# A change to a kernel

A Trainium2 kernel in raw Bass. Each change is traced through the code before it is run; then its result is given, and at the end why.

## The inputs

The reference program's inputs, by name, type and shape:

~~~text
x: float32 [32, 128, 2048]
itok_B_1_7: int32 [32]
itok_B_1_14: int32 [32]
L0_cond_weight: float32 [2048, 2048]
L0_cond_bias: float32 [2048]
L0_cond_lora_a_weights: float32 [8, 16, 2048]
L0_cond_lora_b_weights: float32 [8, 2048, 16]
L0_cond_scaling_factors: float32 [8]
L1_cond_weight: float32 [16, 2048, 2048]
~~~

## The kernel

This version passes the check below. Parts that the changes do not touch are left out, as marked.

~~~python
from contextlib import ExitStack
import concourse.bass as bass
from concourse import mybir
F32 = mybir.dt.float32
F32R = mybir.dt.float32r
I32 = mybir.dt.int32
ALU = mybir.AluOpType
P = 128
NB = 32
T = 16
HT = 8
G = 4
NG = 2
NQ = 8
NA = 8
RANK = 16
NW = 16
C1 = 4
PART = (1, 0, 3, 2)
NU = 8
K = 7
NRAW = 8
NS = 6
NOST = 4
IDS = 5 * NB + 3
STEP = 2048.0
WARM = 10
MM = 0.2267
STEP_US = 48 * MM
LEAD = 13.0
XS_AHEAD = 6.0
X_ROLE = {"b11": (0, 0), "b12": (0, 1), "b21": (1, 0), "b22": (1, 1)}
W_ROLE = {"a11": (0, 0), "a12": (0, 1), "a21": (1, 0), "a22": (1, 1)}
X_PLAIN = (("x", 0, 0), ("x", 1, 0), ("x", 0, 0), ("t", 0), ("x", 1, 1), ("x", 1, 1), ("t", 1))
X_ADDED = {2: (0, 1), 3: (1, 1), 4: (0, 1), 6: (1, 0)}
X_SAVED = {2: 0, 3: 1}
W_PLAIN = (("w", 0, 0), ("w", 0, 1), ("s", 0), ("s", 1), ("s", 2), ("s", 3), ("w", 1, 1))
UNIT = (1, 0, -1, 0, 1, 0, 1)
ORDER = [(0, 0), (0, 1), (1, 0), (1, 1)] + [(g, n) for g in range(NG) for n in range(2, K)]
GRP, NUM = zip(*ORDER)
POS = {gn: q for q, gn in enumerate(ORDER)}
SLOT = ({"X": 0, "Y": 1, "Q": 2, "Z": 1}, {"P": 1, "X": 2, "Y": 2, "Q": 0, "Z": 1})
TARGET = (("X", "Y", "Q", "X", "X", "Z", "X"), ("P", "Y", "Q", "X", "X", "Z", "X"))
STORES = {(0, "Y"): 1, (1, "P"): 2, (0, "Z"): 3, (1, "Z"): 4, (0, "X"): 1, (1, "Q"): 2, (1, "Y"): 1, (0, "Q"): 2, (1, "X"): 3}
FREE_BEHIND = {(1, "P"): (0, "Y"), (0, "Q"): (1, "Y"), (1, "Q"): (0, "X"), (0, "Z"): (1, "P"), (1, "Z"): (0, "Z")}
HOME = {"Y": (0, 0), "Z": (0, 1), "X": (1, 0), "Q": (1, 1)}
MADE_OF = ((1, 0), (1, 1), (0, 0), (0, 1))
MADE = ((1, "m1", 0), (2, "m2", 3))
MADE_AT = (10.0, 22.0, 34.0, 46.0, 58.0, 70.0, 130.0, 146.0)
ADD_FROM = (116.0, 196.0, 396.0)
ADD_EVERY = (10.0, 10.0, 8.0)
class Eight:
    t = ("b11", "b21", "b11", "b21", "b12", "b22", "b12", "b22")
    w = ("a11", "a12", "a21", "a22", "a11", "a12", "a21", "a22")
    blk = (None, 0, None, 2, None, 1, None, 3)
    new_t = (0, 1, 4, 5)
    fresh = (0, 2, 4, 6)
    turn = (0, 2, 4, 6)
    first = (1, 3, 5, 7)
    last = {0: 1, 2: 3, 1: 5, 3: 7}
    x_need = ("b11", "b21", "b12", "b22")
    x_done = (("b11", 0), ("b21", 1), ("b12", 4), ("b22", 5))
    w_need = ("a11", "a12", "a21", "a22")
    w_done = (("a11", 4), ("a12", 5), ("a21", 6), ("a22", 7))
class Seven:
    t = ("b11", "b21", "b11", "b11", "b12", "b22", "b21")
    w = ("a11", "a12", "a11", "a21", "a11", "a12", "a22")
    blk = (0, 0, 1, 3, 3, 1, 2)
    new_t = (0, 1, 2, 3, 4, 5, 6)
    fresh = (0, 1, 3)
    turn = (0, 1, 2, 3, 4, 5, 6)
    first = (0, 2, 3, 6)
    last = {0: 1, 1: 5, 3: 4, 2: 6}
    x_need = ("b11", "b12", "b22", "b21")
    x_done = (("b11", 3), ("b12", 4), ("b22", 5), ("b21", 6))
    w_need = ("a21", "a22", "a11", "a12")
    w_done = (("a21", 3), ("a11", 4), ("a12", 5), ("a22", 6))
PLAIN = (0,)
FORM = [Eight if q in PLAIN else Seven for q in range(NG * K)]
STEPS = [(q, i) for q in range(NG * K) for i in range(len(FORM[q].t))]
NSTEP = len(STEPS)
BEGIN = [STEPS.index((q, 0)) for q in range(NG * K)]
TILES = [(role, h) for role in FORM[POS[0, 2]].w_need for h in range(2)]
def last_step(q, blk):
    return BEGIN[q] + FORM[q].last[blk]
def evicts(s):
    q, i = STEPS[s]
    return FORM[q].blk[i] is not None
def place_steps():
    sets, x_slot, x_step, prior_ev, prior_x = [], [], [], [], []
    side = slot = 1
    for s, (q, i) in enumerate(STEPS):
        form = FORM[q]
        side ^= i in form.turn
        sets.append(side)
        before = [u for u in range(s) if sets[u] == side]
        prior_ev.append(before[-1] if i in form.turn and before else None)
        if i in form.new_t:
            slot ^= 1
            x_slot.append(slot)
            x_step.append(s)
            users = [u for u in range(s) if x_slot[u] == slot]
            prior_x.append(users[-1] if users else None)
        else:
            x_slot.append(x_slot[s - 2])
            x_step.append(x_step[s - 2])
            prior_x.append(None)
    if sets[-1] == 0:
        sets = [1 - k for k in sets]
    if x_slot[-1] == 0:
        x_slot = [1 - k for k in x_slot]
    return sets, x_slot, x_step, prior_ev, prior_x
SETS, X_SLOT, X_STEP, PRIOR_EV, PRIOR_X = place_steps()
def place_tiles(needs, dones):
    slots, freed = [dict(zip(needs[0], range(4)))], [{}]
    for q in range(1, NG * K):
        was = dones[q - 1]
        slots.append({role: slots[-1][old] for role, (old, _) in zip(needs[q], was)})
        freed.append({role: (old, BEGIN[q - 1] + i) for role, (old, i) in zip(needs[q], was)})
    return slots, freed
XS, X_FREED = place_tiles([f.x_need for f in FORM], [f.x_done for f in FORM])
WS, W_FREED = place_tiles([f.w_need for f in FORM], [f.w_done for f in FORM])
def plan_blocks():
    blocks = []
    for s in range(NSTEP):
        for ot in range(4):
            blocks.append(("W", s, ot))
            if (s, ot) == (NSTEP - 5, 3):
                blocks += [("LA", 0, 0), ("LA", 0, 1)]
            if s == NSTEP - 1 and ot in (0, 1):
                blocks += [("LB", 0, 4 * ot + i) for i in range(4)]
    late = {0: {(1, 1): [8, 9], (1, 2): [10], (2, 0): [11], (2, 1): [12], (3, 0): [13], (3, 1): [14], (4, 0): [15]},
            2: {(1, 2): [8], (2, 2): [9], (3, 2): [10], (4, 1): [11], (4, 2): [12], (5, 2): [13], (6, 2): [14],
                (7, 2): [15]}}
    for q in range(NQ):
        for kc in range(C1):
            for u in range(NU):
                for j in range(3):
                    blocks.append(("S", q, kc, u, j))
                    if q == kc == 0:
                        blocks += [("LB", 0, ot) for ot in late[0].get((u, j), [])]
                    if q + 1 == NQ:
                        continue
                    if kc == 0 and (u, j) in (((0, 2), (5, 2)) if q else ((2, 2), (6, 2))):
                        blocks.append(("LA", q + 1, u // 4))
                    if kc == 1 and j == 2:
                        blocks.append(("LB", q + 1, u))
                    if kc == 2:
                        blocks += [("LB", q + 1, ot) for ot in late[2].get((u, j), [])]
    return blocks
def cost_of(b):
    if b[0] == "S":
        return (12 if b[4] == 0 else 6) * MM
    return {"W": 12 * MM, "LA": 2.1, "LB": 0.24}[b[0]]
def program(nc, xt, x1, a0, w0, w1, bt, bias, ids, scal, eye, out):
    blocks = plan_blocks()
    at = {b: n for n, b in enumerate(blocks)}
    ts, te, now = [], [], 0.0
    for b in blocks:
        ts.append(now)
        now += cost_of(b)
        te.append(now)
    end1 = te[at["W", NSTEP - 1, 3]]
    def t_of(s):
        if s < 0:
            return s * STEP_US
        return ts[at["W", s, 0]] if s < NSTEP else end1 + (s - NSTEP) * STEP_US
    def ev_key(s, ot):
        return te[at["W", s, ot if s == NSTEP - 1 else 3]] + 0.4 + 0.1 * ot
    def made_key(p):
        return MADE_AT[p]
    def add_key(n, p):
        return ADD_FROM[n - 1] + ADD_EVERY[n - 1] * p
    def s_slot(b):
        return (3 * b[3] + b[4]) % NS
    def yadd_key(q, ot):
        key = te[at["LB", q, ot]] + 0.3
        if q == 0 and ot >= HT:
            key = max(key, end1 + (7.4 if ot < 12 else 17.0) + 0.2 * ot)
        return key
    def first_free(n):
        if n < 4:
            return max(s for s in range(NSTEP) if X_SLOT[s] == n // 2)
        return max(w for w in range(2 * NSTEP) if w % 3 == n - 4) // 2
    splits = []
    for s, (q, i) in enumerate(STEPS):
        for h in range(2):
            key = t_of(s) + (24 * h - 48) * MM + (3.2 if FORM[q] is Seven and (i, h) == (4, 0) else 0.25)
            splits.append((key - (6.0 if s == 0 else 0.0), "W", (s, h)))
        if X_STEP[s] == s:
            for c in range(2):
                splits.append((t_of(s - 1) + 0.2 + 1.6 * c - (6.0 if s == 0 else 0.0), "T", (s, c)))
    weights = [b for b in blocks if b[0] == "S"]
    for n, b in enumerate(weights):
        if n >= NS:
            m = n - NS
            prior = weights[m + 1] if b[4] == 1 else weights[m]
            free = te[at[prior]]
        else:
            free = te[at["W", first_free(n), 3]]
        key = end1 + 0.2 + 1.5 * (n - 2) if 2 <= n < NS else free + 0.2
        splits.append((max(key, ts[at[b]] - LEAD), "S", b[1:]))
    for q in range(NQ):
        for b in range(G):
            for half in range(2):
                if q == 0 and half == 0:
                    key = te[at["LB", 0, 7]] + 3.2 + 1.2 * b
                elif q == 0:
                    for part in range(2):
                        key = yadd_key(0, 11 + 4 * part) + 1.0 + 1.0 * b
                        splits.append((key, "Y", (0, 1, b, part)))
                    continue
                else:
                    key = te[at["S", q - 1, C1 - 1, 7 if half else 3, 2]] + (1.0 if half else 0.5) + 4.0 * b
                splits.append((key, "Y", (q, half, b, 2)))
        for half in range(2):
            for pair in range(2):
                if q == 0:
                    key = t_of(NSTEP - 2) + 3.0 + pair if half == 0 else te[at["LB", 0, 7]] + 5.0 + 3.6 * pair
                elif half == 0:
                    key = ts[at["S", q - 1, 1, 0, 0]] - 10.0 + 4.0 * pair
                else:
                    key = te[at["LB", q, 7]] + 0.5 + 2.0 * pair
                splits.append((key, "BS", (q, half, pair)))
    splits.sort(key=lambda t: (t[0], t[1], t[2]))
    number = {(kind, *index): n for n, (_, kind, index) in enumerate(splits)}
    split_key = {(kind, *index): key for key, kind, index in splits}
    def lo_key(*what):
        return split_key[what] + 1.2
    loads = []
    for q in range(NG * K):
        n = NUM[q]
        for role in X_ROLE:
            for c in range(2):
                if q == 0:
                    key = -30.0 + {"b11": 1.5, "b21": 6.0, "b12": 16.0, "b22": 18.0}[role] + 1.2 * c
                else:
                    key = lo_key("T", X_FREED[q][role][1], c) + 1.5
                loads.append((key, "x", (q, role, c)))
                if n in X_SAVED:
                    loads.append((key + 22.0, "xsave", (q, role, c)))
        for role in W_ROLE:
            for h in range(2):
                if q == 0:
                    key = -30.0 + {"a11": 1.0, "a12": 4.0, "a21": 10.0, "a22": 13.0}[role] + 1.2 * h
                else:
                    key = lo_key("W", W_FREED[q][role][1], h) + 1.5
                loads.append((key, "w", (q, role, h)))
    for p in range(8):
        for i in range(4):
            loads.append((made_key(p) - 12.0 + 0.1 * i, "made", (p, i)))
        for n in range(2):
            loads.append((made_key(p) + 3.0 + 3.0 * n, "keep", (p, n)))
            loads.append((add_key(n + 1, 0) - 44.0 + 4.0 * p, "base", (n + 1, p)))
    tile_no = [None] * NRAW
    free_at = []
    for role in ("a21", "a11", "a12", "a22"):
        for h in range(2):
            step = BEGIN[-1] + dict(FORM[-1].w_done)[role]
            free_at.append((WS[NG * K - 1][role] * 2 + h, lo_key("W", step, h) + 1.0, ("W", step, h)))
    free_at = {k: (key, what) for k, key, what in free_at}
    raw_user = {k: what for k, (_, what) in free_at.items()}
    free_at = {k: key for k, (key, _) in free_at.items()}
    raw_of, raw_prior, raw_fill, fills = {}, {}, {}, [0] * NRAW
    for key, kind, index in splits:
        if kind not in ("S", "BS"):
            continue
        what = (kind, *index)
        k = min(free_at, key=lambda i: free_at[i])
        raw_of[what], raw_prior[what] = k, raw_user[k]
        fills[k] += 32 if kind == "BS" else 16
        raw_fill[what] = fills[k]
        loads.append((free_at[k], "raw", what))
        raw_user[k], free_at[k] = what, key + 1.5
    adds, sums = [], []
    for q in range(NG * K):
        n, s0 = NUM[q], BEGIN[q]
        for role in ("a11", "a22"):
            for h in range(2):
                if UNIT[n]:
                    if q == 0:
                        key = {"a11": -28.0, "a22": 0.0}[role] + 4.0 * h
                    else:
                        key = lo_key("W", W_FREED[q][role][1], h) + 11.0
                    adds.append((key, "unit", (q, role, h)))
        if n in X_ADDED:
            for role in X_ROLE:
                for c in range(2):
                    adds.append((lo_key("T", X_FREED[q][role][1], c) + 10.5, "acc", (q, role, c)))
        if FORM[q] is Eight:
            continue
        for h in range(2):
            adds.append((t_of(s0 - 2 + h) + 0.3, "s1", (q, h)))
            adds.append((t_of(s0 + h) + 0.3, "s2", (q, h)))
            adds.append((t_of(s0 + 2) + 0.3 + 2.5 * h, "s4", (q, h)))
            adds.append((t_of(s0 + 3) + 0.3 + 2.5 * h, "s3", (q, h)))
        for c in range(2):
            sums.append((t_of(s0 - 1) + 6.0 + 0.1 * c, "t3", (q, c)))
            sums.append((t_of(s0 - 1) + 8.3 if c == 0 else t_of(s0) + 6.5, "t2", (q, c)))
            sums.append((t_of(s0) + 8.0 + 0.1 * c, "t4", (q, c)))
            sums.append((t_of(s0 + 1) + 8.0 + 0.1 * c, "t1", (q, c)))
    for g in range(NG):
        q3 = POS[g, 3]
        z_at = {0: (q3, 3), 1: (q3 + 1, 2), 3: (q3 + 1, 3), 2: (q3 + 1, 4)}
        if FORM[q3] is Eight:
            z_at = {0: (q3, 4), 2: (q3, 6), 1: (q3, 7), 3: (q3 + 1, 2)}
        w_at = {0: (q3 + 2, 2), 2: (q3 + 2, 3), 3: (q3 + 2, 4), 1: (q3 + 3, 2)}
        for blk in range(4):
            for oh in range(2):
                for name, (q, i) in (("z", z_at[blk]), ("w", w_at[blk])):
                    sums.append((t_of(BEGIN[q] + i) + 8.3 + 0.1 * oh, name, (g, blk, oh)))
    for p in range(8):
        for n in range(2):
            adds.append((made_key(p) + 3.0 * n, MADE[n][1], (p,)))
        for n in range(1, 4):
            adds.append((add_key(n, p), "more", (n, p)))
    for key, kind, index in splits:
        if kind == "S" and index[2] // 2 == PART[index[1]]:
            adds.append((key - 1.0, "eye", index))
    adds.sort(key=lambda t: (t[0], t[1], t[2]))
    pool_no, count = {}, 0
    for _, kind, index in adds:
        if kind not in ("acc", "more"):
            count += 1
            pool_no[(kind, *index)] = count
    sums.sort()
    sum_no = {(kind, *index): i + 1 for i, (_, kind, index) in enumerate(sums)}
    fast, slow = [], []
    for s, (q, i) in enumerate(STEPS):
        if evicts(s):
            for ot in range(4):
                (fast if NUM[q] in (0, 2) and i in FORM[q].first else slow).append((ev_key(s, ot), s, ot))
    fast.sort()
    slow.sort()
    ev_no = {(s, ot): i + 1 for rows in (fast, slow) for i, (_, s, ot) in enumerate(rows)}
    by_copy = {(s, ot) for _, s, ot in fast}
    def out_no(q, kc, b):
        return (q * C1 + kc) * G + b
    for g in range(NG):
        for name, n in (("Y", 1), ("Z", 5), ("X", 6), ("Q", 4)):
            for blk in range(4):
                key = ev_key(last_step(POS[g, n], blk), 3) + 1.2
                if name == "Q":
                    key = max(k for k, kind, index in sums if kind == "w" and index[:2] == (g, blk)) + 3.0
                if name == "Z":
                    key = t_of(BEGIN[POS[g, 6]]) + (3.0 + 5.0 * blk if g == 0 else 1.5 * (0, 2, 3, 1)[blk] - 7.0)
                if (g, name) == (0, "X") and blk:
                    key = t_of(BEGIN[POS[1, 2]]) + {1: 5.0, 3: 16.0, 2: 30.0}[blk]
                loads.append((key, "store", (g, name, blk)))
    for blk in range(4):
        loads.append((ev_key(last_step(POS[1, 0], blk), 3) + 6.0, "store", (1, "P", blk)))
        loads.append((t_of(BEGIN[POS[1, 3]] + (-1, 1, 5, 2)[blk]), "back", (blk,)))
    la_key = ev_key(last_step(NG * K - 2, 2), 3) + 6.0
    for q in range(NQ):
        if q == 0:
            loads += [(la_key + kh, "la", (0, kh)) for kh in range(2)]
            for b in range(G):
                loads.append((la_key - XS_AHEAD, "xs", (0, 0, b)))
                loads.append((t_of(BEGIN[-1]) - 3.0, "xs", (0, 1, b)))
                loads.append((t_of(BEGIN[-1] + 3) + 5.0, "y", (0, 0, 2, b)))
                loads.append((ev_key(NSTEP - 2, 3) + 7.0, "y", (0, 1, 0, b)))
                loads.append((ev_key(NSTEP - 1, 3) + 3.0, "y", (0, 1, 1, b)))
        else:
            begin = ts[at["S", q - 1, 0, 0, 0]]
            first = te[at["LA", q - 1, 0]] + 45.0 if q > 1 else te[at["LA", 0, 0]] + 6.0
# ... lines 366 to 383 left out
    loads.sort(key=lambda t: (t[0], t[1], t[2]))
    with ExitStack() as ctx:
        def sem(name):
            return ctx.enter_context(nc.semaphore(name))
        def sb(name, shape, dt=F32, where=ctx):
            return where.enter_context(nc.sbuf_tensor(name, shape, dt))
# ... lines 390 to 427 left out
        bank = [ctx.enter_context(nc.psum_tensor(f"acc{i}", [P, 512], F32)) for i in range(8)]
# ... lines 429 to 452 left out
        s_lo = sem("s_lo")
        s_mm = sem("s_mm")
        s_copy = sem("s_copy")
        s_ev = sem("s_ev")
# ... lines 457 to 464 left out
        w_sums = nc.dram_tensor("w_sums", (4, 2, 2, 2, P, 1024), F32).ap()
        x_sums = nc.dram_tensor("x_sums", (NG, 2, 2, 2, 2, P, 1024), F32).ap()
        x_part = nc.dram_tensor("x_part", (4, P, 2048), F32).ap()
        y0 = nc.dram_tensor("y0", (NB, 2, P, 1024), F32).ap()
# ... lines 469 to 479 left out
        def x_tile(q, role, c):
            return xb[:, XS[q][role], c, :]
        def w_tile(q, role, h):
            return wb[:, WS[q][role], h, :]
        def x_ready(eng, q, role, c):
            if (q, role) in added_no:
                eng.wait_ge(s_xa[XS[q][role]][c], added_no[q, role])
            else:
                eng.wait_ge(s_xb[XS[q][role]][c], 16 * (q + 1))
        def x_saved(eng, q, role, c):
            if (q, role) in saved_no:
                eng.wait_ge(s_xv[XS[q][role]][c], saved_no[q, role])
        def w_loaded(eng, q, role, h):
            eng.wait_ge(s_wb[WS[q][role]][h], 16 * (q + 1))
        def w_ready(eng, q, role, h):
            if ("unit", q, role, h) in pool_no:
                eng.wait_ge(s_pool, pool_no["unit", q, role, h])
            else:
                w_loaded(eng, q, role, h)
        def ev_done(eng, s, ot):
            eng.wait_ge(s_copy if (s, ot) in by_copy else s_ev, ev_no[s, ot])
        def stored(eng, g, name, blk):
            eng.wait_ge(s_y0[SLOT[g][name]][blk], 16 * STORES[g, name])
        def free_slot(eng, g, name, blk):
            if (g, name) in FREE_BEHIND:
                stored(eng, *FREE_BEHIND[g, name], blk)
        def blk_view(slot, blk):
            return acc[:, slot, blk, :].rearrange("p (b m) -> p b m", b=G)
        def tile_view(slot, blk, ot):
            return blk_view(slot, blk)[:, :, P * ot:P * ot + P]
        def made_tile(p, i):
            c = (4 * (p % 2) + i) * 1024
            return acc[:, 2].rearrange("p k n -> p (k n)")[:, c:c + 1024]
        def made_loaded(eng, p, i):
            eng.wait_ge(s_ml[p % 2][i], 16 * (p // 2 + 1))
        def made_kept(eng, p, n):
            eng.wait_ge(s_mv[p % 2][n], 16 * (p // 2 + 1))
        def sum_stored(eng, n, p):
            if n == 0:
                made_kept(eng, p, 0)
            else:
                eng.wait_ge(s_more[p], 16 * n)
        def w_part(big_o, big_k, p):
            role, h = TILES[p]
            o, k = W_ROLE[role]
            return w0[2 * big_o + o, 2 * big_k + k, h]
        def w_sum(n, p):
            role, h = TILES[p]
            o, k = W_ROLE[role]
            return w_sums[n, o, k, h]
        def bank_at(s, ot):
            return bank[4 * SETS[s] + ot]
        def by_batch(t):
            return t[:].rearrange("p (b n) -> p b n", b=G)
        def lb_bank(q, ot):
            if ot < 8:
                return ot % 4
            return 4 + (ot % 4 if q else ot % 3)
        def la_bank(q):
            return bank[7] if q else bank[3]
        def acca_of(q, b):
            return la_bank(q)[32 * b:32 * b + 32, P * b:P * b + P]
        def s_bank(kc, b):
            return bank[4 * (kc % 2) + b]
        def x_half(q, kh, b):
            return ystage[:, 1, b, :] if (q, kh) == (0, 1) else xst[:, b, :]
        def load_order(eng, what, q):
            top = (NB, NW, NA, 2)[what]
            lo, hi = (G * q, G * q + G) if what < 3 else (q, q + 1)
            _, values = nc.values_load_multi_w_load_instructions(
                order_i[0:1, what, lo:hi], engines=[eng.engine], min_val=0, max_val=top - 1)
            return values
        def load_flags(eng, what, top):
            _, values = nc.values_load_multi_w_load_instructions(
                order_i[0:1, what, 0:NQ], engines=[eng.engine], min_val=0, max_val=top)
            return values
# ... lines 556 to 574 left out
        scalar_tasks, vector_tasks = [], []
        for n, (key, kind, index) in enumerate(splits):
            scalar_tasks.append((key, "hi", n, index))
            vector_tasks.append((key + 1.2, "lo", n, index))
        for key, s, ot in fast:
            scalar_tasks.append((key, "ev", 0, (s, ot)))
        for key, s, ot in slow:
            vector_tasks.append((key, "ev", 0, (s, ot)))
        for key, kind, index in sums:
            vector_tasks.append((key, kind, 0, index))
        vector_tasks.append((4.0, "order", 0, ()))
# ... lines 586 to 594 left out
        scalar_tasks.sort(key=lambda t: (t[0], t[2], t[1], t[3]))
        vector_tasks.sort(key=lambda t: (t[0], t[2], t[1], t[3]))
# ... lines 597 to 608 left out
        def _(eng):
            registers = {}
            def order(what, q):
                if (what, q) not in registers:
                    registers.pop((what, q - 3), None)
                    registers[what, q] = load_order(eng, what, q)
                return registers[what, q]
# ... lines 616 to 632 left out
            def save_x(q, role, c):
                k, j = X_ROLE[role]
                x_ready(eng, q, role, c)
                eng.dma_start(x_sums[GRP[q], X_SAVED[NUM[q]], k, j, c], x_tile(q, role, c))\
                    .then_inc(s_xv[XS[q][role]][c], 16)
# ... lines 638 to 650 left out
            def load_made(p, i):
                if p >= 2:
                    eng.wait_ge(s_pool, pool_no[MADE[i // 2][1], p - 2])
                    if i in (1, 2):
                        made_kept(eng, p - 2, i - 1)
                eng.dma_start(made_tile(p, i), w_part(*MADE_OF[i], p)).then_inc(s_ml[p % 2][i], 16)
            def keep_made(p, n):
                tile, kind, what = MADE[n]
                eng.wait_ge(s_pool, pool_no[kind, p])
                eng.dma_start(w_sum(what, p), made_tile(p, tile)).then_inc(s_mv[p % 2][n], 16)
            def base_sum(n, p):
                eng.dma_start(w_sum(n, p), w_part(0, 0, p)).then_inc(s_base[n - 1], 16)
# ... lines 663 to 681 left out
            def part_back(blk):
                stored(eng, 0, "Q", blk)
                stored(eng, 1, "P", blk)
                eng.dma_start(acc[:, SLOT[1]["X"], blk, :], x_part[blk]).then_inc(s_back[blk], 16)
            def y0_stored(slot, blks=range(4)):
                for blk in blks:
                    eng.wait_ge(s_y0[slot][blk], 16 * (2, 4, 3)[slot])
# ... lines 689 to 705 left out
            for key, kind, index in loads:
# ... lines 707 to 709 left out
                if kind == "x":
                    if index[:2] != (0, "b11"):
                        load_x(*index)
                elif kind == "xsave":
# ... lines 714 to 720 left out
                elif kind == "base":
                    base_sum(*index)
                elif kind == "store":
                    store_y0(*index)
                elif kind == "back":
                    part_back(*index)
                elif kind == "raw":
                    load_raw(index)
                elif kind == "la":
                    q, kh = index
                    if q == 0:
                        y0_stored(1, (2,))
                    else:
                        eng.wait_ge(s_mm, at["LA", q - 1, kh] + 1)
                    for b in range(G):
                        src = a0[bass.ds(order(2, q)[b], 1), b % 2, kh].rearrange("a p n -> (a p) n")
                        eng.dma_start(la_s[:, kh, b, :], src).then_inc(s_la[kh], 16)
                elif kind == "xs":
                    q, kh, b = index
                    if (q, kh, b) == (0, 1, 0):
                        y0_stored(0, (2, 3))
                    elif (q, kh, b) == (0, 0, 0):
                        y0_stored(1, (0, 1))
                    elif kh and q:
                        eng.wait_ge(s_mm, at["LA", q, 0] + 1)
                    elif q:
                        eng.wait_ge(s_mm, at["LA", q - 1, 1] + 1)
                    src = xt[bass.ds(order(0, q)[b], 1), kh].rearrange("a p n -> (a p) n")
                    eng.dma_start(x_half(q, kh, b), src).then_inc(s_xs[kh], 16)
                elif kind == "y":
                    q, half, part, b = index
                    cols = slice(0, 1024) if part == 2 else slice(512 * part, 512 * part + 512)
                    if q:
                        for p in (0, 1) if (q, half) == (1, 1) else (2,):
                            eng.wait_ge(s_lo, number["Y", q - 1, half, b, p] + 1)
                    elif b == 0 and half == 0:
                        y0_stored(0)
                        y0_stored(1)
                        for blk in range(4):
                            stored(eng, 0, "Q", blk)
                    elif b == 0:
                        if part == 0:
                            eng.wait_ge(s_mm, at["LA", 0, 1] + 1)
                        y0_stored(2, (2 * part, 2 * part + 1))
                    done = s_ys[2 if part == 1 else half]
                    src = y0[bass.ds(order(0, q)[b], 1), half].rearrange("a p n -> (a p) n")
                    eng.dma_start(ystage[:, half, b, cols], src[:, cols]).then_inc(done, 16)
                elif kind == "out":
                    q, kc, b = index
                    i = out_no(q, kc, b)
                    batch = order(0, q)[b]
                    eng.wait_ge(s_ev1, i + 1)
                    dst = out[bass.ds(batch, 1), :, PART[kc] * 512:PART[kc] * 512 + 512]
                    eng.dma_start(dst.rearrange("a p n -> (a p) n"), ost[:, i % NOST, :]).then_inc(s_out[i % NOST], 16)
                else:
                    eng.dma_start(scal_s[:], scal).then_inc(s_const, 16)
                    eng.dma_start(bias_s[:], bias).then_inc(s_const, 16)
            for k in range(NOST):
                eng.wait_ge(s_out[k], 16 * (NB * C1 // NOST))
        @block.gpsimd
        def _(eng):
            eng.memset(tiny[:, 0:1], 0.0).then_inc(s_ones, 1)
            eng.memset(ones, 1.0).then_inc(s_ones, 1)
            eng.wait_ge(s_eye, 16)
            def beside(eng, s):
                if s in before_ev:
                    eng.wait_ge(*before_ev[s])
                eng.wait_ge(s_mm, at["W", s, 3] + 1)
            for key, kind, index in adds:
                if kind == "acc":
                    q, role, c = index
                    k, j = X_ROLE[role]
                    big_k, big_j = X_ADDED[NUM[q]]
                    eng.wait_ge(s_xb[XS[q][role]][c], 16 * (q + 1))
                    eng.dma_start(x_tile(q, role, c), x1[GRP[q], 2 * big_k + k, 2 * big_j + j, c],
                                  accum_op=ALU.add).then_inc(s_xa[XS[q][role]][c], 16)
                    continue
                if kind == "more":
                    n, p = index
                    if n == 3:
                        made_kept(eng, p, 1)
                    else:
                        eng.wait_ge(s_base[n - 1], 128)
                    if n > 1:
                        eng.wait_ge(s_more[p], 16 * (n - 1))
                    if n != 2:
                        made_kept(eng, p, 0)
                    eng.dma_start(w_sum(n, p), w_part(1, 0, p) if n == 2 else w_sum(0, p), accum_op=ALU.add,
                                  max_dma_last_dim=4096).then_inc(s_more[p], 16)
                    continue
                if kind == "unit":
                    q, role, h = index
                    w_loaded(eng, q, role, h)
                    v = w_tile(q, role, h).rearrange("p (s n) -> p s n", s=2)[:, :, 256 * h:256 * h + P]
                    ins = eng.tensor_tensor(v, v, eye_s[:], ALU.add if UNIT[NUM[q]] > 0 else ALU.subtract)
                elif kind == "s1":
                    q, h = index
                    beside(eng, BEGIN[q] - 3 + h)
                    w_loaded(eng, q, "a21", h)
                    w_ready(eng, q, "a22", h)
                    a21, a22 = w_tile(q, "a21", h), w_tile(q, "a22", h)
                    ins = eng.tensor_tensor(a21, a21, a22, ALU.add)
                elif kind == "s2":
                    q, h = index
                    beside(eng, BEGIN[q] - 1 + h)
                    eng.wait_ge(s_lo, number["W", BEGIN[q], h] + 1)
                    eng.wait_ge(s_pool, pool_no["s1", q, h])
                    s1, a11 = w_tile(q, "a21", h), w_tile(q, "a11", h)
                    ins = eng.tensor_tensor(a11, s1, a11, ALU.subtract)
                elif kind == "s4":
                    q, h = index
                    beside(eng, BEGIN[q] + 1)
                    eng.wait_ge(s_lo, number["W", BEGIN[q] + 1, h] + 1)
                    eng.wait_ge(s_pool, pool_no["s2", q, h])
                    s2, a12 = w_tile(q, "a11", h), w_tile(q, "a12", h)
                    ins = eng.tensor_tensor(a12, a12, s2, ALU.subtract)
                elif kind == "s3":
                    q, h = index
                    beside(eng, BEGIN[q] + 2)
                    eng.wait_ge(s_lo, number["W", BEGIN[q] + 2, h] + 1)
                    eng.wait_ge(s_pool, pool_no["s4", q, h])
                    s2, a22 = w_tile(q, "a11", h), w_tile(q, "a22", h)
                    ins = eng.tensor_tensor(s2, a22, s2, ALU.subtract)
                elif kind in ("m1", "m2"):
                    p, = index
                    i = 0 if kind == "m1" else 2
                    made_loaded(eng, p, i)
                    made_loaded(eng, p, i + 1)
                    ins = eng.tensor_tensor(made_tile(p, 1 if i == 0 else 2), made_tile(p, i), made_tile(p, i + 1),
                                            ALU.subtract)
                else:
                    q, kc, u, j = index
                    what = ("S", q, kc, u, j)
                    eng.wait_ge(s_raw[raw_of[what]], raw_fill[what])
                    t, c = raw[:, raw_of[what], :], 2 * u % 4
                    for s2 in range(2):
                        v = t[:, 512 * s2 + P * (c + s2):512 * s2 + P * (c + s2) + P]
                        ins = eng.tensor_tensor(v, v, eye_s[:, 0], ALU.add)
                ins.then_inc(s_pool, 1)
        @block.scalar
        def _(eng):
            for c in range(2):
                eng.dma_start(x_tile(0, "b11", c), x1[0, 0, 0, c]).then_inc(s_xb[0][c], 16)
            eng.wait_ge(s_ones, 1)
            eng.copy(tiny[:, 1:2], tiny[:, 0:1])
            for key, what, n, index in scalar_tasks:
                if what == "ev1":
                    q, kc, b = index
                    if n >= NOST:
                        eng.wait_ge(s_out[n % NOST], 16 * (n // NOST))
                    eng.wait_ge(s_mm, at["S", q, kc, NU - 1, max(0, b - 1)] + 1)
                    eng.copy(ost[:, n % NOST, :], s_bank(kc, b)[:]).then_inc(s_ev1, 1)
                    continue
                if what == "ev":
                    s, ot = index
# ... lines 876 to 879 left out
                    free_slot(eng, g, name, blk)
                    eng.wait_ge(s_mm, at["W", s, ot] + 1)
                    eng.copy(tile_view(slot, blk, ot), by_batch(bank_at(s, ot))).then_inc(s_copy, 1)
                    continue
                kind = splits[n][1]
                if kind == "W":
                    s, h = index
# ... lines 887 to 889 left out
                    else:
                        eng.wait_ge(s_pool, pool_no[("s2", "s1", "s3", "s4")[i - 2], q, h])
                    tile = 2 * s + h - 3
                    if tile >= 0:
                        eng.wait_ge(s_mm, at["W", tile // 2, 2 * (tile % 2) + 1] + 1)
                elif kind == "T":
                    s, c = index
# ... lines 897 to 899 left out
                    else:
                        eng.wait_ge(s_sum, sum_no[{2: "t2", 3: "t1", 4: "t3", 6: "t4"}[i], q, c])
                    if PRIOR_X[s] is not None:
                        eng.wait_ge(s_mm, at["W", PRIOR_X[s], 3] + 1)
                elif kind == "Y":
                    q, half, b, part = index
                    last_ot = HT * half + (3 if part == 0 else 7)
                    eng.wait_ge(s_ya, T * q + last_ot + 1)
                    if q:
                        eng.wait_ge(s_mm, at["S", q - 1, C1 - 1, 7 if half else 3, 2] + 1)
                    elif half:
                        for blk in range(4):
# ... lines 912 to 914 left out
                elif kind == "BS":
                    q, half, two = index
                    if half:
                        eng.wait_ge(s_mm, at["LB", q, 7] + 1)
                    elif q:
                        eng.wait_ge(s_mm, at["LB", q - 1, 15] + 1)
                    else:
                        for blk in range(4):
# ... lines 923 to 927 left out
                    ins.then_inc(s_hi, 1)
                    continue
                else:
                    q, kc, u, j = index
# ... lines 932 to 937 left out
                    if m >= 0:
                        eng.wait_ge(s_mm, at[weights[m + 1] if j == 1 else weights[m]] + 1)
                    else:
                        eng.wait_ge(s_mm, at["W", first_free(m + NS), 3] + 1)
                src, hi, _ = split_views(kind, index)
                eng.copy(hi, src).then_inc(s_hi, 1)
        @block.vector
        def _(eng):
# ... lines 946 to 969 left out
            for key, what, n, index in vector_tasks:
                if what == "order":
# ... lines 972 to 979 left out
                    eng.tensor_tensor(order_i[:, 3, 0:NQ], quads[:, :, 2], quads[:, :, 3], ALU.not_equal)\
                        .then_inc(s_order, 1)
                    continue
                if what == "mask":
                    eng.wait_ge(s_const, 32)
# ... lines 985 to 992 left out
                    eng.wait_ge(s_mask, 3)
                    continue
                if what in ("t1", "t2", "t3", "t4"):
                    q, c = index
                    b11, b12, b21, b22 = (x_tile(q, role, c) for role in X_ROLE)
                    if what == "t3":
                        x_saved(eng, q, "b12", c)
                        x_ready(eng, q, "b12", c)
                        x_ready(eng, q, "b22", c)
                        ins = eng.tensor_tensor(b12, b22, b12, ALU.subtract)
                    elif what == "t2":
                        eng.wait_ge(s_lo, number["T", BEGIN[q], c] + 1)
                        eng.wait_ge(s_sum, sum_no["t3", q, c])
                        x_saved(eng, q, "b11", c)
                        ins = eng.tensor_tensor(b11, b11, b12, ALU.add)
                    elif what == "t4":
                        eng.wait_ge(s_lo, number["T", BEGIN[q] + 1, c] + 1)
                        eng.wait_ge(s_sum, sum_no["t2", q, c])
                        x_saved(eng, q, "b21", c)
                        ins = eng.tensor_tensor(b21, b21, b11, ALU.subtract)
                    else:
                        eng.wait_ge(s_lo, number["T", BEGIN[q] + 2, c] + 1)
                        eng.wait_ge(s_sum, sum_no["t4", q, c])
                        ins = eng.tensor_tensor(b11, b22, b11, ALU.subtract)
                    ins.then_inc(s_sum, 1)
                    continue
                if what in ("z", "w"):
                    g, blk, oh = index
# ... lines 1021 to 1029 left out
                    else:
                        eng.wait_ge(s_sum, sum_no["z", g, blk, oh])
                        eng.tensor_tensor(q, x, q, ALU.add).then_inc(s_sum, 1)
                    continue
                if what == "low":
                    q, = index
                    eng.wait_ge(s_mm, at["LA", q, 1] + 1)
                    if q:
                        eng.wait_ge(s_mm, at["LB", q - 1, T - 1] + 1)
                    for b in range(G):
                        rows, cols = slice(32 * b, 32 * b + 32), slice(P * b, P * b + P)
# ... lines 1041 to 1050 left out
                    ins.then_inc(s_low, 1)
                    continue
                if what == "yadd":
                    q, ot = index
                    eng.wait_ge(s_mm, at["LB", q, ot] + 1)
                    half = ot // HT
                    if q == 0 and ot >= 12:
# ... lines 1058 to 1061 left out
                    eng.scalar_tensor_tensor(out=v, in0=by_batch(bank[lb_bank(q, ot)]), scalar=bias_s[:, ot:ot + 1],
                                             in1=v, op0=ALU.add, op1=ALU.add).then_inc(s_ya, 1)
                    continue
                if what == "ev":
                    s, ot = index
# ... lines 1067 to 1089 left out
                    else:
                        ev_done(eng, BEGIN[q] + {1: 0, 4: 3, 5: 2}[i], ot)
                    eng.wait_ge(s_mm, at["W", s, ot] + 1)
                    got = by_batch(bank_at(s, ot))
                    if k == 5 and opens:
# ... lines 1095 to 1100 left out
                    ins.then_inc(s_ev, 1)
                    continue
                kind = splits[n][1]
                eng.wait_ge(s_hi, n + 1)
                if kind == "BS":
                    _, two = index[1:]
                    src = raw[0:2 * RANK, raw_of[(kind,) + index], :]
                    eng.tensor_tensor(bs[64:96, two, :], src, bs[0:32, two, :], ALU.subtract).then_inc(s_lo, 1)
                    continue
                src, hi, lo = split_views(kind, index)
                eng.tensor_tensor(lo, src, hi, ALU.subtract).then_inc(s_lo, 1)
        @block.tensor
        def _(eng):
# ... lines 1114 to 1123 left out
            for blk in blocks:
                if blk[0] == "W":
# ... lines 1126 to 1156 left out
                    for i, (kt, v, w) in enumerate(order_of):
# ... lines 1158 to 1166 left out
                        ins = eng.matmul(dst, ws1[:, k, v, col:col + P],
                                         tx[:, X_SLOT[s], w, 512 * kt:512 * kt + 512],
                                         start=fresh and i == 0, stop=i == 11, skip_group_check=True)
                    ins.then_inc(s_mm, 1)
                elif blk[0] == "LA":
                    _, q, kh = blk
# ... lines 1173 to 1181 left out
                    for t in range(HT):
                        for b in range(G):
                            ins = eng.matmul(acca_of(q, b), la_s[:, kh, b, 32 * t:32 * t + 32],
                                             x_half(q, kh, b)[:, P * t:P * t + P],
                                             start=(kh == 0 and t == 0), stop=(kh == 1 and t == HT - 1),
                                             tile_position=(0, 32 * b), skip_group_check=True)
                    ins.then_inc(s_mm, 1)
                elif blk[0] == "LB":
                    _, q, ot = blk
# ... lines 1191 to 1203 left out
                    for two in range(2):
                        cols = slice(2 * P * two, 2 * P * two + 2 * P)
                        ins = eng.matmul(dst[:, cols], bs[0:96, two, P * (ot % HT):P * (ot % HT) + P],
                                         lows[0:96, cols], start=True, stop=True, skip_group_check=True)
                    ins.then_inc(s_mm, 1)
                else:
                    _, q, kc, u, j = blk
# ... lines 1211 to 1241 left out
                    for i, (v, w) in enumerate(((0, 0), (0, 1), (1, 0)) if w_lo_first or not y_parts else
# ... lines 1243 to 1245 left out
                        if v:
                            for m in y_parts:
                                eng.wait_ge(s_lo, m)
                        for s2 in range(2):
                            unit = (2 * u + s2 + HT) % T
                            part = ws2[:, n, w, 512 * s2:512 * s2 + 512]
                            if j == 2:
                                part = ws2[:, bass.ds(slot, 1), w, 512 * s2:512 * s2 + 512]\
                                    .rearrange("p a n -> p (a n)")
                            for b in lanes:
                                ins = eng.matmul(s_bank(kc, b)[:], ops[:, unit, v, P * b:P * b + P], part,
                                                 start=u == 0 and s2 == 0 and i == 0,
                                                 stop=u == NU - 1 and s2 == 1 and i == 2)
                    ins.then_inc(s_mm, 1)
def kernel(x, itok_B_1_7, itok_B_1_14, L0_cond_weight, L0_cond_bias, L0_cond_lora_a_weights,
           L0_cond_lora_b_weights, L0_cond_scaling_factors, L1_cond_weight):
# ... lines 1262 to 1266 left out
    at = np.arange(NB)
# ... lines 1268 to 1276 left out
    arrays = {
# ... lines 1278 to 1285 left out
        "ids": c(np.hstack([np.tile(id14, (NB, 1)), id14[:, None], np.tile(at, (NB, 1)), at[:, None],
                            np.asarray(itok_B_1_7)[:, None], at[:, None] < at, STEP * (at[:, None] > at),
                            np.tile(places, (NB, 1))]).astype(np.int32)),
        "scal": c(np.broadcast_to(np.concatenate([np.asarray(L0_cond_scaling_factors), np.arange(NA)])
                                  .astype(np.float32), (P, 2 * NA))),
        "eye": np.tile(np.eye(P, dtype=np.float32), (1, 2)),
    }
    nc = bacc.Bacc("TRN2", target_bir_lowering=False, num_devices=1, dynamic_dma_scratch_size=1024)
    aps = {name: nc.dram_tensor(name, a.shape, mybir.dt.from_np(a.dtype), kind="ExternalInput").ap()
           for name, a in arrays.items()}
    o = nc.dram_tensor("out", (NB, P, T * P), F32, kind="ExternalOutput").ap()
# ... lines 1297 to 1300 left out
~~~

## The check

Each version is built for the chip and then run in the instruction-level simulator with its race detector on. The run must end, and the outputs must be finite and agree with the reference within bounds. A version can fail by a data race, a semaphore race, a deadlock, NaN or inf, wrong values, a read of memory that it has not written, or a refusal by the build. The simulator fills memory that was never written with NaN and refuses most reads of bytes that still belong to an earlier tile.

## Change 1, to the kernel above

~~~diff
--- before.py
+++ after.py
@@ -46,9 +46,9 @@
 HOME = {"Y": (0, 0), "Z": (0, 1), "X": (1, 0), "Q": (1, 1)}
 MADE_OF = ((1, 0), (1, 1), (0, 0), (0, 1))
 MADE = ((1, "m1", 0), (2, "m2", 3))
-MADE_AT = (10.0, 22.0, 34.0, 46.0, 58.0, 70.0, 130.0, 146.0)
-ADD_FROM = (116.0, 196.0, 396.0)
-ADD_EVERY = (10.0, 10.0, 8.0)
+MADE_AT = (46.0, 54.0, 62.0, 70.0, 118.0, 128.0, 138.0, 190.0)
+ADD_FROM = (130.0, 208.0, 386.0)
+ADD_EVERY = (9.5, 7.0, 8.0)
 class Eight:
     t = ("b11", "b21", "b11", "b21", "b12", "b22", "b12", "b22")
     w = ("a11", "a12", "a21", "a22", "a11", "a12", "a21", "a22")
@@ -75,7 +75,7 @@
     x_done = (("b11", 3), ("b12", 4), ("b22", 5), ("b21", 6))
     w_need = ("a21", "a22", "a11", "a12")
     w_done = (("a21", 3), ("a11", 4), ("a12", 5), ("a22", 6))
-PLAIN = (0,)
+PLAIN = ()
 FORM = [Eight if q in PLAIN else Seven for q in range(NG * K)]
 STEPS = [(q, i) for q in range(NG * K) for i in range(len(FORM[q].t))]
 NSTEP = len(STEPS)
@@ -182,14 +182,16 @@
         if n < 4:
             return max(s for s in range(NSTEP) if X_SLOT[s] == n // 2)
         return max(w for w in range(2 * NSTEP) if w % 3 == n - 4) // 2
+    def begins(s):
+        return {0: -6.0, 2: 4.5}.get(s, 0.0)
     splits = []
     for s, (q, i) in enumerate(STEPS):
         for h in range(2):
             key = t_of(s) + (24 * h - 48) * MM + (3.2 if FORM[q] is Seven and (i, h) == (4, 0) else 0.25)
-            splits.append((key - (6.0 if s == 0 else 0.0), "W", (s, h)))
+            splits.append((key + begins(s), "W", (s, h)))
         if X_STEP[s] == s:
             for c in range(2):
-                splits.append((t_of(s - 1) + 0.2 + 1.6 * c - (6.0 if s == 0 else 0.0), "T", (s, c)))
+                splits.append((t_of(s - 1) + 0.2 + 1.6 * c + begins(s), "T", (s, c)))
     weights = [b for b in blocks if b[0] == "S"]
     for n, b in enumerate(weights):
         if n >= NS:
@@ -233,7 +235,7 @@
         for role in X_ROLE:
             for c in range(2):
                 if q == 0:
-                    key = -30.0 + {"b11": 1.5, "b21": 6.0, "b12": 16.0, "b22": 18.0}[role] + 1.2 * c
+                    key = -30.0 + {"b11": 1.5, "b21": 6.0, "b12": 14.0, "b22": 12.0}[role] + 1.2 * c
                 else:
                     key = lo_key("T", X_FREED[q][role][1], c) + 1.5
                 loads.append((key, "x", (q, role, c)))
@@ -242,7 +244,7 @@
         for role in W_ROLE:
             for h in range(2):
                 if q == 0:
-                    key = -30.0 + {"a11": 1.0, "a12": 4.0, "a21": 10.0, "a22": 13.0}[role] + 1.2 * h
+                    key = -30.0 + {"a11": 1.0, "a12": 4.0, "a21": 10.0, "a22": 11.0}[role] + 1.2 * h
                 else:
                     key = lo_key("W", W_FREED[q][role][1], h) + 1.5
                 loads.append((key, "w", (q, role, h)))
@@ -279,7 +281,7 @@
             for h in range(2):
                 if UNIT[n]:
                     if q == 0:
-                        key = {"a11": -28.0, "a22": 0.0}[role] + 4.0 * h
+                        key = {"a11": -28.0, "a22": 10.0}[role] + 4.0 * h
                     else:
                         key = lo_key("W", W_FREED[q][role][1], h) + 11.0
                     adds.append((key, "unit", (q, role, h)))
@@ -290,11 +292,21 @@
         if FORM[q] is Eight:
             continue
         for h in range(2):
-            adds.append((t_of(s0 - 2 + h) + 0.3, "s1", (q, h)))
-            adds.append((t_of(s0 + h) + 0.3, "s2", (q, h)))
+            if q == 0:
+                adds.append((11.0 + 4.0 * h, "s1", (q, h)))
+                adds.append((16.0 + 3.0 * h, "s2", (q, h)))
+            else:
+                adds.append((t_of(s0 - 2 + h) + 0.3, "s1", (q, h)))
+                adds.append((t_of(s0 + h) + 0.3, "s2", (q, h)))
             adds.append((t_of(s0 + 2) + 0.3 + 2.5 * h, "s4", (q, h)))
             adds.append((t_of(s0 + 3) + 0.3 + 2.5 * h, "s3", (q, h)))
         for c in range(2):
+            if q == 0:
+                sums.append((t_of(1) + 0.5 + 1.5 * c, "t3", (q, c)))
+                sums.append((t_of(1) + 1.0 + 1.5 * c, "t2", (q, c)))
+                sums.append((t_of(1) + 8.0 + 0.1 * c, "t4", (q, c)))
+                sums.append((t_of(1) + 9.0 + 0.1 * c, "t1", (q, c)))
+                continue
             sums.append((t_of(s0 - 1) + 6.0 + 0.1 * c, "t3", (q, c)))
             sums.append((t_of(s0 - 1) + 8.3 if c == 0 else t_of(s0) + 6.5, "t2", (q, c)))
             sums.append((t_of(s0) + 8.0 + 0.1 * c, "t4", (q, c)))
@@ -785,7 +797,8 @@
             def beside(eng, s):
                 if s in before_ev:
                     eng.wait_ge(*before_ev[s])
-                eng.wait_ge(s_mm, at["W", s, 3] + 1)
+                if s >= 0:
+                    eng.wait_ge(s_mm, at["W", s, 3] + 1)
             for key, kind, index in adds:
                 if kind == "acc":
                     q, role, c = index
~~~

### Trace

1. The hunks in order.
 - `MADE_AT`, `ADD_FROM`, `ADD_EVERY`: new keys for the "made", "keep", "base", "m1", "m2" and "more" tasks. They order the load queue and the gpsimd queue and touch acc slot 2, `s_ml`, `s_mv`, `s_pool`, `s_more`, `s_base`.
 - `PLAIN = ()`: product 0 becomes Seven, which changes NSTEP, SETS, X_SLOT, XS, WS and BEGIN.
 - `begins(s)`: split keys of step 0 stay 6.0 early, those of step 2 move 4.5 later.
 - Load keys of b12, b22, a22 at q == 0.
 - Key of unit a22 at q == 0.
 - Keys for s1, s2 and t1 to t4 at q == 0.
 - `beside` skips the `s_mm` wait for negative s.

2. Geometry of `PLAIN = ()`. NSTEP goes from 8 + 13*7 = 99 to 98. Every index of Seven is in `turn` and `new_t`, so sides and slots run 0, 1, 0, 1, ...; step 97 gets set 1 and x slot 1, and neither flip is taken. XS[0] is b11:0, b12:1, b22:2, b21:3. The scalar prologue loads b11 with `s_xb[0][c]`, and b11 is still slot 0. WS[0] is a21:0, a22:1, a11:2, a12:3. TILES uses FORM[4], already Seven. The indexing is consistent.

3. Does `beside` with a negative step break something? For q = 0, s1 passes -3 and -2, and s2 passes -1 and 0. `at["W", -3, 3]` would be a missing key, and `if s >= 0:` avoids it. For s2 h = 1 the wait is W 0,3. The skipped waits order no q = 0 data: s1 has `w_loaded` for a21 and `w_ready` for a22. s2 has the `s_lo` wait on the split of (0, h), so a11 is rewritten only after it was read. This closes.

4. Gpsimd order at q = 0: unit a11 at -28 and -24, unit a22 h0 at 10, s1 h0 at 11, unit a22 h1 at 14, s1 h1 at 15, s2 at 16 and 19, s4 at 22.06 and 24.56, s3 at 32.9 and 35.4. Each s1 follows its unit, so the `pool_no` that its `w_ready` waits for is ahead of it on the queue. s2 h1 waits for the matmuls of step 0, whose splits have earlier keys. Scalar W (2,0) has key 21.76 - 10.88 + 0.25 + 4.5 = 15.63 and waits on s2 h0. That s2 needs s1 h0 and the lo of (0,0), neither behind W (2,0). No cycle follows.

5. Vector order at q = 0, with t_of(1) = 10.88: t3 c0 11.38, t2 c0 11.88, t3 c1 12.88, t2 c1 13.38; then the lo of T (2,0) at 16.78 and of T (2,1) at 18.38; t4 at 18.88 and 18.98; t1 at 19.88 and 19.98. t2 waits on the lo of T (0,c), due near -15. t4 waits on the lo of T (1,c), due near 1.4 and 3.0. t1 waits on the lo of T (2,c), already behind it on the same engine. Scalar T (2,0), key 15.58, waits on t2 c0, which waits for nothing later. The `sum_no` chain keeps t3, t2, t4, t1 in order, and t1 waits on the lo of T (2,c), so b11 holds t2 until its split and until t4 has read it. This closes too.

6. The new load keys for b12 (-16), b22 (-18) and a22 (-19) only reorder initial loads. Readers wait on `s_xb` and `s_wb` counts. `load_x` and `load_w` are left out.

7. `MADE_AT` against the load queue. The keys are `made_key(p) - 12.0 + 0.1 * i` for "made" and `made_key(p) + 3.0 + 3.0 * n` for "keep". All go into the one list `loads`, sorted, and one engine's block walks it with `for key, kind, index in loads:`. Both `load_made` and `keep_made` issue on that block's `eng`.
 Does a "made" ever wait on a "keep" behind it? `load_made` for p >= 2 has `made_kept(eng, p - 2, i - 1)` for i in (1, 2), that is `eng.wait_ge(s_mv[p % 2][n], 16 * (p // 2 + 1))` with the earlier p.

8. Old keys first. p = 2: MADE_AT 34, made at 22.0 to 22.3; keep (0,0) at 13 and keep (0,1) at 16, both ahead. p = 4: made from 46, keep (2,1) at 40. p = 7: made from 134, keep (5,1) at 76. Every wait had its increment queued earlier.

9. New keys.
 - p = 0: made 34.0 to 34.3, keep (0,0) at 49.0, keep (0,1) at 46 + 6 = 52.0.
 - p = 1: made 42.0, keep at 57.0 and 60.0.
 - p = 2: made at 62 - 12 = 50.0, 50.1, 50.2, 50.3.

 In queue order: keep (0,0) 49.0, made (2,0) 50.0, made (2,1) 50.1, made (2,2) 50.2, made (2,3) 50.3, keep (0,1) 52.0.
 Made (2,0) waits for m1 of p = 0 on `s_pool`, key 46. Made (2,1) waits `s_mv[0][0]` >= 16, issued at 49.0. Made (2,2) waits for m2 of p = 0 and then `made_kept(eng, 0, 1)`: `s_mv[0][1]` >= 16.

10. Who increments `s_mv[0][1]`? Only `keep_made(p, 1)` with even p: `.then_inc(s_mv[p % 2][n], 16)`. The first is keep (0,1) at 52.0, behind the waiting instruction on the same stream; the next is p = 2, later still. Can another engine supply it? The gpsimd "more" tasks wait on `s_mv` but increment `s_more`, and `base_sum` increments `s_base`. Can the queue pass the wait? The Trainium skill's DMA page says a semaphore wait happens on the issuing sequencer before dispatch, so the later DMA is not issued. `s_mv[0][1]` stays 0.

11. Does something reorder the list? The sort is by key, kind, index, and 50.2 < 52.0 leaves no tie. The short dispatch lines for these two kinds are left out, but both helpers use the same `eng`. The stop is independent of timing.

12. The remaining places. p = 3 repeats it: made (3,2) at 58.2, keep (1,1) at 60.0. p = 4: made from 106, keep (2,1) at 68. p = 5: 116 against 76. p = 6: 126 against 124. p = 7: 178 against 134. Those hold. For "more", n = 1 starts at 130 while p = 7 is kept at 193 and 196; its key 130 + 66.5 = 196.5 lies after m2 of p = 7 at 193. Bases for n = 1 start at 86, on the queue already stopped.

13. Weighing. The Seven form for product 0 holds in its waits and orders. The compressed `MADE_AT` places two load-queue waits ahead of the stores that meet them. The first is made (2,2), certain on every schedule. No printed access before it looks unordered or unwritten. The queue stops there, later x and w loads never issue, and the other engines starve. The forecast is a deadlock.

Verdict before the run: it deadlocks (chance of passing: 4 in 100).

### Result

The version deadlocked.

~~~text
DeadlockException: Deadlock detected!
simulate(): machine quiescent with 6 timeline(s) still parked — deadlock:
  Core 0: SP waits for an instruction of its own.
  Core 0: SP is stuck at I-109 (DMACopy, kernel.py:668): s_mv0_1 (Sem150) is 0 and must be >= 16. SP I-115 (DMACopy, kernel.py:672) would add 16, but comes 3 instructions after this wait, on the same engine; 3 more instructions would add to it.
  Core 0: DVE is stuck at I-15955 (TensorTensor, kernel.py:1124): s_hi (Sem181) is 31 and must be >= 32. ACT I-11513 (TensorCopy, kernel.py:956) would add 1, but comes 1 instruction after I-11512, where ACT is stuck; 1228 more instructions would add to it.
  Core 0: PL is stuck at I-10021 (EventSemaphore, just before kernel.py:862): s_ml0_2 (Sem143) is 16 and must be >= 32. SP I-109 (DMACopy, kernel.py:668) would add 16, but SP is stuck at it; 2 more instructions would add to it.
  Core 0: ACT is stuck at I-11512 (EventSemaphore, just before kernel.py:956): s_wb3_1 (Sem140) is 16 and must be >= 32. SP I-113 (DMACopy, kernel.py:662) would add 16, but comes 2 instructions after I-109, where SP is stuck; 12 more instructions would add to it.
  Core 0: PE is stuck at I-20887 (EventSemaphore, just before kernel.py:1180): s_hi (Sem181) is 31 and must be >= 32. ACT I-11513 (TensorCopy, kernel.py:956) would add 1, but comes 1 instruction after I-11512, where ACT is stuck; 1228 more instructions would add to it.
~~~

## Trying a fix

Steps 9, 10 and 12 found it: SP I-109 is made (2,2), waiting for `s_mv0_1` >= 16 from I-115, keep (0,1). Same-parity `MADE_AT` entries must differ by over 17.8; 46/62 and 54/70 differ by 16. Earlier first entries mend both and leave later keys alone.

~~~diff
--- before.py
+++ after.py
@@ -47,5 +47,5 @@
 MADE_OF = ((1, 0), (1, 1), (0, 0), (0, 1))
 MADE = ((1, "m1", 0), (2, "m2", 3))
-MADE_AT = (46.0, 54.0, 62.0, 70.0, 118.0, 128.0, 138.0, 190.0)
+MADE_AT = (42.0, 50.0, 62.0, 70.0, 118.0, 128.0, 138.0, 190.0)
 ADD_FROM = (130.0, 208.0, 386.0)
 ADD_EVERY = (9.5, 7.0, 8.0)
~~~

Keep (0,1) now has key 48.0 against 50.2 for made (2,2), and keep (1,1) 56.0 against 58.2. The other same-parity gaps are at least 20. The moved loads at 30 and 38 have no slot wait, and m1 at 42 follows s3 of product 0 at 35.4. Semaphore totals and space are unchanged. The main risk is a fault beyond the old stop, such as an eviction order in left-out lines under `PLAIN = ()`. Chance of passing: 85 in 100.

The patched version passed the check.

The pass confirms that the stop at made (2, 2) is gone and that the patched version meets no second deadlock or race in the simulator; the patched version was not run on a chip. The patch cures the fault: both short gaps become 20, with no wait added. It gives up the later start of m1, m2 and their loads and stores for p = 0 and 1, by 4.0 in key. No printed place is left to mend; the choice between moving p = 0, 1 earlier and p = 2, 3 later was not tested.

## Why change 1 failed

When a wait in a sorted queue cannot be met without an increment from the same queue, the sort must place that increment ahead of the wait. Made (p, 2) sorts at MADE_AT[p] - 11.8 and keep (p - 2, 1) at MADE_AT[p - 2] + 6, which is where the limit of 17.8 comes from. The passing kernel has the same helpers, protected by gaps of at least 24. A chip would hang as well: by the DMA page the semaphore wait is held on the issuing sequencer before dispatch (not run).

The trace in hindsight. The forecast of a deadlock was right. Steps 9 and 10 decided it and hold. The message's "3 more instructions" fits the stores for p = 2, 4 and 6.

Step 11 noted the left-out dispatch lines; the message settles that doubt by placing both copies on SP. Step 6 leaves `load_x` and `load_w` unseen; the pass of the patched version, which keeps the new load keys, shows no fault there. The second inversion, in step 12, was never reached in the failing run; the patched version sorts keep (1, 1) at 56.0, before made (3, 2) at 58.2.

To carry over. When a change retimes keys that sort tasks into one engine's queue, recompute for each wait on that queue whether every task of the same queue whose increment the wait needs still sorts earlier, here for every pair of `MADE_AT` entries two apart.
